# Loop order and semaphore waits of the layer-0 QKV projection on the tensor engine

A Trainium2 kernel in raw Bass, reviewed for correctness before it was run.

## The reference

~~~python
import numpy as np
import jax
import jax.numpy as jnp
def _softmax(x, axis=-1):
    return jax.nn.softmax(x, axis=axis)
def _gelu(x):
    return jax.nn.gelu(x, approximate=True)
def _silu(x):
    return jax.nn.silu(x)
def _sigmoid(x):
    return jax.nn.sigmoid(x)
def _layernorm(x, axis=-1, eps=1e-05):
    m = jnp.mean(x, axis=axis, keepdims=True)
    v = jnp.var(x, axis=axis, keepdims=True)
    return (x - m) / jnp.sqrt(v + eps)
def _scatter_add(tgt, idx, src, axis=0):
    return tgt.at[idx].add(src)
def _segment_sum(src, seg, n):
    return jax.ops.segment_sum(src, seg, n)
kernel_name = 'mk_recurrent_d2_jaxref_r8_aeaab0'
def setup_inputs(seed: int=0):
    np.random.seed(seed)
    _w = jnp.asarray
    def _L0_attn_setup():
        import jax, jax.numpy as jnp
        import numpy as np
        HIDDEN = 256
        N_HEADS = 16
        N_KV_HEADS = 4
        HEAD_DIM = HIDDEN // N_HEADS
        ROPE_THETA = 10000.0
        B, S = (1, 256)
        def _apply_rope(x, position_ids, theta=ROPE_THETA):
            b, s, h, hd = x.shape
            dim_half = hd // 2
            inv_freq = 1.0 / theta ** (jnp.arange(0, dim_half, 2, dtype=jnp.float32) / dim_half)
            freqs = position_ids[:, :, None].astype(jnp.float32) * inv_freq[None, None, :]
            cos = jnp.cos(freqs)[:, :, None, :]
            sin = jnp.sin(freqs)[:, :, None, :]
            x_rot = x[..., :dim_half].reshape(b, s, h, dim_half // 2, 2)
            x0, x1 = (x_rot[..., 0], x_rot[..., 1])
            rotated = jnp.stack([x0 * cos - x1 * sin, x0 * sin + x1 * cos], axis=-1)
            rotated = rotated.reshape(b, s, h, dim_half)
            return jnp.concatenate([rotated, x[..., dim_half:]], axis=-1)
        key = jax.random.key(seed)
        k0, k1, k2, k3, k4 = jax.random.split(key, 5)
        std = 0.02
        return {'hidden_states': jax.random.normal(k0, (B, S, HIDDEN), dtype=jnp.float32), 'Wq': jax.random.normal(k1, (HIDDEN, N_HEADS * HEAD_DIM), dtype=jnp.float32) * std, 'Wk': jax.random.normal(k2, (HIDDEN, N_KV_HEADS * HEAD_DIM), dtype=jnp.float32) * std, 'Wv': jax.random.normal(k3, (HIDDEN, N_KV_HEADS * HEAD_DIM), dtype=jnp.float32) * std, 'Wo': jax.random.normal(k4, (HIDDEN, HIDDEN), dtype=jnp.float32) * std}
    _L0_attn_in = _L0_attn_setup()
    def _L0_ffn_setup():
        import jax, jax.numpy as jnp
        import numpy as np
        HIDDEN = 256
        INTER = 1024
        BATCH, LOCAL_SEQ = (2, 512)
        key = jax.random.key(seed)
        k1, k2, k3 = jax.random.split(key, 3)
        h_shard = jax.random.normal(k1, (BATCH, LOCAL_SEQ, HIDDEN), dtype=jnp.float32)
        w_gate_up = jax.random.normal(k2, (2 * INTER, HIDDEN), dtype=jnp.float32) * 0.02
        w_down = jax.random.normal(k3, (HIDDEN, INTER), dtype=jnp.float32) * 0.02
        return {'h_shard': h_shard, 'w_gate_up': w_gate_up, 'w_down': w_down}
    _L0_ffn_in = _L0_ffn_setup()
    def _L1_attn_setup():
        import jax, jax.numpy as jnp
        import numpy as np
        ROPE_THETA = 10000.0
        def rope(t, rot_dim):
            S = t.shape[-2]
            half = rot_dim // 2
            inv_freq = 1.0 / ROPE_THETA ** (jnp.arange(0, rot_dim, 2, dtype=jnp.float32) / rot_dim)
            freqs = jnp.arange(S, dtype=jnp.float32)[:, None] * inv_freq[None, :]
            freqs = jnp.repeat(freqs, 2, axis=-1)
            cos, sin = (jnp.cos(freqs), jnp.sin(freqs))
            t_rot, t_pass = (t[..., :rot_dim], t[..., rot_dim:])
            x = t_rot.reshape(*t_rot.shape[:-1], half, 2)
            rh = jnp.stack([-x[..., 1], x[..., 0]], axis=-1).reshape(t_rot.shape)
            t_rot = t_rot * cos + rh * sin
            return jnp.concatenate([t_rot, t_pass], axis=-1)
        def feature_map(x):
            norm = jnp.sqrt(jnp.sum(x * x, axis=-1, keepdims=True))
            return x / jnp.maximum(norm, 1e-12)
        key = jax.random.key(seed)
        kx, kwi, kwo = jax.random.split(key, 3)
        B, S, D = (8, 512, 256)
        scale = 0.02
        return {'X': jax.random.normal(kx, (B, S, D), dtype=jnp.float32), 'W_in': jax.random.normal(kwi, (3 * D, D), dtype=jnp.float32) * scale, 'b_in': jnp.zeros((3 * D,), dtype=jnp.float32), 'W_out': jax.random.normal(kwo, (D, D), dtype=jnp.float32) * scale, 'b_out': jnp.zeros((D,), dtype=jnp.float32)}
    _L1_attn_in = _L1_attn_setup()
    def _L1_ffn_setup():
        import jax, jax.numpy as jnp
        import numpy as np
        H, I, E = (256, 512, 8)
        B, S = (2, 256)
        key = jax.random.key(seed)
        ks = jax.random.split(key, 5)
        scale = 0.02
        return {'hidden_states': jax.random.normal(ks[0], (B, S, H), dtype=jnp.float32), 'router_w': jax.random.normal(ks[1], (H, E), dtype=jnp.float32) * scale, 'gate_w': jax.random.normal(ks[2], (E, H, I), dtype=jnp.float32) * scale, 'up_w': jax.random.normal(ks[3], (E, H, I), dtype=jnp.float32) * scale, 'down_w': jax.random.normal(ks[4], (E, I, H), dtype=jnp.float32) * scale}
    _L1_ffn_in = _L1_ffn_setup()
    _d = {'L0_attn_hidden_states': _L0_attn_in['hidden_states'], 'L0_attn_Wq': _L0_attn_in['Wq'], 'L0_attn_Wk': _L0_attn_in['Wk'], 'L0_attn_Wv': _L0_attn_in['Wv'], 'L0_attn_Wo': _L0_attn_in['Wo'], 'L0_ffn_w_gate_up': _L0_ffn_in['w_gate_up'], 'L0_ffn_w_down': _L0_ffn_in['w_down'], 'L1_attn_W_in': _L1_attn_in['W_in'], 'L1_attn_b_in': _L1_attn_in['b_in'], 'L1_attn_W_out': _L1_attn_in['W_out'], 'L1_attn_b_out': _L1_attn_in['b_out'], 'L1_ffn_router_w': _L1_ffn_in['router_w'], 'L1_ffn_gate_w': _L1_ffn_in['gate_w'], 'L1_ffn_up_w': _L1_ffn_in['up_w'], 'L1_ffn_down_w': _L1_ffn_in['down_w']}
    _x0 = _d['L0_attn_hidden_states']
    _d['L0_attn_hidden_states'] = jax.random.normal(jax.random.fold_in(jax.random.key(seed), 1), (2, 512, 256), dtype=_x0.dtype)
    del _x0
    return _d
def reference(L0_attn_hidden_states, L0_attn_Wq, L0_attn_Wk, L0_attn_Wv, L0_attn_Wo, L0_ffn_w_gate_up, L0_ffn_w_down, L1_attn_W_in, L1_attn_b_in, L1_attn_W_out, L1_attn_b_out, L1_ffn_router_w, L1_ffn_gate_w, L1_ffn_up_w, L1_ffn_down_w):
    def _L0_attn_ref(hidden_states, Wq, Wk, Wv, Wo):
        import jax, jax.numpy as jnp
        import numpy as np
        HIDDEN = 256
        N_HEADS = 16
        N_KV_HEADS = 4
        HEAD_DIM = HIDDEN // N_HEADS
        ROPE_THETA = 10000.0
        B, S = (1, 256)
        def _apply_rope(x, position_ids, theta=ROPE_THETA):
            b, s, h, hd = x.shape
            dim_half = hd // 2
            inv_freq = 1.0 / theta ** (jnp.arange(0, dim_half, 2, dtype=jnp.float32) / dim_half)
            freqs = position_ids[:, :, None].astype(jnp.float32) * inv_freq[None, None, :]
            cos = jnp.cos(freqs)[:, :, None, :]
            sin = jnp.sin(freqs)[:, :, None, :]
            x_rot = x[..., :dim_half].reshape(b, s, h, dim_half // 2, 2)
            x0, x1 = (x_rot[..., 0], x_rot[..., 1])
            rotated = jnp.stack([x0 * cos - x1 * sin, x0 * sin + x1 * cos], axis=-1)
            rotated = rotated.reshape(b, s, h, dim_half)
            return jnp.concatenate([rotated, x[..., dim_half:]], axis=-1)
        b, s, _ = hidden_states.shape
        groups = N_HEADS // N_KV_HEADS
        q = (hidden_states @ Wq).reshape(b, s, N_HEADS, HEAD_DIM)
        k = (hidden_states @ Wk).reshape(b, s, N_KV_HEADS, HEAD_DIM)
        v = (hidden_states @ Wv).reshape(b, s, N_KV_HEADS, HEAD_DIM)
        position_ids = jnp.broadcast_to(jnp.arange(s)[None, :], (b, s))
        q = _apply_rope(q, position_ids)
        k = _apply_rope(k, position_ids)
        if groups > 1:
            k = jnp.repeat(k, groups, axis=2)
            v = jnp.repeat(v, groups, axis=2)
        scale = 1.0 / jnp.sqrt(jnp.float32(HEAD_DIM))
        scores = jnp.einsum('bshd,bthd->bhst', q, k) * scale
        attn = jax.nn.softmax(scores, axis=-1)
        out = jnp.einsum('bhst,bthd->bshd', attn, v)
        out = out.reshape(b, s, HIDDEN)
        return out @ Wo
    def _L0_ffn_ref(h_shard, w_gate_up, w_down):
        import jax, jax.numpy as jnp
        import numpy as np
        HIDDEN = 256
        INTER = 1024
        BATCH, LOCAL_SEQ = (2, 512)
        batch, local_seq, hidden = h_shard.shape
        gate_up = jnp.einsum('bsh,oh->bso', h_shard, w_gate_up)
        gate, up = jnp.split(gate_up, 2, axis=-1)
        h = jax.nn.silu(gate) * up
        out = jnp.einsum('bsi,hi->bsh', h, w_down)
        return out
    def _L1_attn_ref(X, W_in, b_in, W_out, b_out):
        import jax, jax.numpy as jnp
        import numpy as np
        ROPE_THETA = 10000.0
        def rope(t, rot_dim):
            S = t.shape[-2]
            half = rot_dim // 2
            inv_freq = 1.0 / ROPE_THETA ** (jnp.arange(0, rot_dim, 2, dtype=jnp.float32) / rot_dim)
            freqs = jnp.arange(S, dtype=jnp.float32)[:, None] * inv_freq[None, :]
            freqs = jnp.repeat(freqs, 2, axis=-1)
            cos, sin = (jnp.cos(freqs), jnp.sin(freqs))
            t_rot, t_pass = (t[..., :rot_dim], t[..., rot_dim:])
            x = t_rot.reshape(*t_rot.shape[:-1], half, 2)
            rh = jnp.stack([-x[..., 1], x[..., 0]], axis=-1).reshape(t_rot.shape)
            t_rot = t_rot * cos + rh * sin
            return jnp.concatenate([t_rot, t_pass], axis=-1)
        def feature_map(x):
            norm = jnp.sqrt(jnp.sum(x * x, axis=-1, keepdims=True))
            return x / jnp.maximum(norm, 1e-12)
        D = X.shape[-1]
        QKV = jnp.einsum('bsd,ed->bse', X, W_in) + b_in
        Q, K, V = jnp.split(QKV, 3, axis=-1)
        rot_dim = D // 2
        Q = rope(Q, rot_dim)
        K = rope(K, rot_dim)
        A = jnp.sum(feature_map(K) * V, axis=-2)
        Y = A[:, None, :] * Q
        Y = jnp.einsum('bsd,ed->bse', Y, W_out) + b_out
        return Y + X
    def _L1_ffn_ref(hidden_states, router_w, gate_w, up_w, down_w):
        import jax, jax.numpy as jnp
        import numpy as np
        H, I, E = (256, 512, 8)
        B, S = (2, 256)
        hidden_shape = hidden_states.shape
        x = hidden_states.reshape(-1, hidden_shape[-1])
        route = jax.nn.sigmoid(x @ router_w)
        max_ind = jnp.argmax(route, axis=1)
        max_prob = jnp.take_along_axis(route, max_ind[:, None], axis=1)
        out = jnp.zeros_like(x)
        num_experts = gate_w.shape[0]
        for e in range(num_experts):
            mask = (max_ind == e)[:, None]
            h = jax.nn.silu(x @ gate_w[e]) * (x @ up_w[e])
            out = out + jnp.where(mask, h @ down_w[e], 0.0)
        out = out * max_prob
        return out.reshape(hidden_shape)
    x = L0_attn_hidden_states
    xn = _layernorm(x, axis=-1)
    s = _L0_attn_ref(xn, L0_attn_Wq, L0_attn_Wk, L0_attn_Wv, L0_attn_Wo)
    g = _silu(_L0_ffn_ref(xn, L0_ffn_w_gate_up, L0_ffn_w_down))
    x = x + s * g
    xn = _layernorm(x, axis=-1)
    s = _L1_attn_ref(xn, L1_attn_W_in, L1_attn_b_in, L1_attn_W_out, L1_attn_b_out)
    g = _silu(_L1_ffn_ref(xn, L1_ffn_router_w, L1_ffn_gate_w, L1_ffn_up_w, L1_ffn_down_w))
    x = x + s * g
    return x
_drawn_inputs = setup_inputs
def setup_inputs(seed=0):
    import zlib
    import numpy as np
    out = dict(_drawn_inputs(seed))
    spreads = {'L1_attn_b_in': (0.0, 0.8), 'L1_attn_b_out': (0.0, 0.8)}
    factors = {'L0_attn_Wq': 8.0,
     'L0_attn_Wk': 8.0,
     'L0_attn_Wv': 8.0,
     'L0_attn_Wo': 8.0,
     'L0_ffn_w_gate_up': 8.0,
     'L0_ffn_w_down': 8.0,
     'L1_attn_W_in': 8.0,
     'L1_attn_W_out': 8.0,
     'L1_ffn_router_w': 8.0,
     'L1_ffn_gate_w': 7.611,
     'L1_ffn_up_w': 7.553,
     'L1_ffn_down_w': 7.551}
    for name, (base, spread) in spreads.items():
        noise = np.random.default_rng([zlib.crc32(name.encode()), seed]).standard_normal(out[name].shape)
        drawn = base * np.exp(spread * noise) if base else spread * noise
        out[name] = jnp.asarray(drawn.astype(out[name].dtype))
    for name, factor in factors.items():
        out[name] = (out[name] * factor).astype(out[name].dtype)
    return out
~~~

## The kernel before

This version passed the check below.

Parts that the change does not touch are left out, as marked.

~~~python
from contextlib import ExitStack
import numpy as np
import concourse.bass as bass
from concourse import mybir
ALU = mybir.AluOpType
ACT = mybir.ActivationFunctionType
F32 = mybir.dt.float32
BF16 = mybir.dt.bfloat16
F32R = mybir.dt.float32r
I32 = mybir.dt.int32
AX = mybir.AxisListType.X
P = 128
B, S, D = 2, 512, 256
TOK = B * S
NT = TOK // P
TB = S // P
KD = D // P
HEADS, KVH, HD = 16, 4, 16
GR = HEADS // KVH
QKH = HEADS + KVH
INTER = 1024
NI = INTER // P
E, EI = 8, 512
KE = EI // P
EW = 2 * KD * EI + KE * D
MT = TOK // P + E - 1
SLOTS = MT * P
SPLIT = 3
WARM_UP = 14
ROWS_WARM, TILE_WARM, SUM_WARM = 14, 10, 0
NSTACK = 6
KS = NSTACK * HD
KM = KS + SPLIT
RW = D + 4
TOKEN_COL, PROB_COL = D, D + 1
XR = TOK // P
FIRST_EXPERTS = 3
SURE = TOK // P
VW = 32
QK_AT = 8192 + 2048 + NI * S
WGU_AT = 4096
LN_EPS = 1e-5
UNITS = B * KVH
STEPS = UNITS * TB
ROT = D // 2
# ... lines 46 to 88 left out
SCORES_OF = ((0, 4), (4, 9), (9, 13), (13, 16))
SLACK, AHEAD = 3, 16
class Clock:
    PE = {"prob": .22, "score": .22, "values": .9, "stack_T": .45, "gate": .65, "up": .65, "down": .43, "heads_norm": .43, "max_rows": .22,
          "attn_T": .43, "wo": 1.7, "wo_half": 1.7, "rows_T": .43, "logits": 3.4}
    AFTER = .07
    ROWS_MOVED = 3.7
# ... lines 96 to 251 left out
def two_gated_blocks(nc, x_in, wqkv_in, wo_in, wgu_in, wdn_in, win_in, bin_in, wout_in, bout_in,
# ... lines 253 to 256 left out
    xs_dram = nc.dram_tensor("slot_rows", (SLOTS, RW), F32, kind="Internal").ap()
    y_dram = nc.dram_tensor("expert_results", (TOK, D), F32, kind="Internal").ap()
    with ExitStack() as ctx:
        def sb(name, shape, dt=F32):
            return ctx.enter_context(nc.sbuf_tensor(name, shape, dt))
        def sem(name):
            return ctx.enter_context(nc.semaphore(name))
        def two_views(name, shape, parts):
            with nc.sbuf_tensor(name, shape, F32) as whole:
# ... lines 266 to 358 left out
        ps = ctx.enter_context(nc.psum_tensor("ps", [P, 8, 512], F32))
# ... lines 360 to 362 left out
        names = ("acol_psum acol_ready act_step attn_T_ready branch_free branch_psum branch_ready const_loaded "
# ... lines 364 to 366 left out
                 "out_ready parts_done parts_in pool_step prob_ready product_done product_ready qT_psum qT_ready qk_copied qkv1_psum "
                 "qkv1_ready qkv_psum results_stored rope_q rows_T rows_norm scattered score_ready slots "
                 "slots_copied slots_emptied stack_T stack_copied stack_copied2 std_ready tanh_done tile_experts "
                 "up_free up_ready v_copied values_done vone wdn_loaded wgu_loaded wo_loaded wo_ready "
                 "wqkv_loaded wsc_ready x1_part xnT_psum xnT_ready xsT_ready xs_T y_half y_ready y_tanh ").split()
        s = {n: sem(n) for n in names}
        row_sem = [sem(f"max_rows_moved{a}") for a in range(2)]
# ... lines 374 to 548 left out
        def _(pool):
# ... lines 550 to 560 left out
            def lower_rows(b):
                for k in range(KD):
                    pool.wait_ge(s["x_high_ready"], KD * b + k + 1)
                    pool.wait_ge(s["qkv_psum"], TB * (b + 1))
                    xk = xnT[:, k, S * b:S * b + S]
                    nc.gpsimd.tensor_tensor(x_low(b, k), xk, x_high(b, k).bitcast(F32), ALU.subtract).then_inc(s["x_low_ready"], 1)
# ... lines 567 to 617 left out
        def _(act):
# ... lines 619 to 629 left out
            for k in range(KD):
                act.wait_ge(s["xnT_psum"], k + 1)
                nc.scalar.activation(xnT[:, k, 0:S], ps[:, k, :], ACT.Copy).then_inc(s["xnT_ready"], 1)
            def projections(b):
                lo = 4 - 4 * b
                act.wait_ge(s["qkv_psum"], TB * (b + 1))
                for c in range(2):
                    nc.scalar.activation(qk[:, TB * b + 2 * c:TB * b + 2 * c + 2, :], ps[:, lo + 2 * c:lo + 2 * c + 2, 0:QKH * HD],
# ... lines 638 to 644 left out
            def round_rows(b, k):
                act.wait_ge(s["xnT_ready"], KD * (b + 1))
                nc.scalar.activation(x_high(b, k), xnT[:, k, S * b:S * b + S], ACT.Copy).then_inc(s["x_high_ready"], 1)
            act.wait_ge(s["wgu_loaded"], 16)
# ... lines 649 to 773 left out
        def _(dve):
# ... lines 775 to 807 left out
            for k in range(KD):
                dve.wait_ge(s["xnT_psum"], KD + k + 1)
                nc.vector.tensor_copy(xnT[:, k, S:2 * S], ps[:, KD + k, :]).then_inc(s["xnT_ready"], 1)
            def qkv1_bias(j):
                dve.wait_ge(s["qkv1_psum"], j + 1)
# ... lines 813 to 884 left out
                                                   ).then_inc(free_sem[bk], 1)
                elif kind == "hidden":
                    c = it[1]
                    b, i = divmod(c, NI)
                    bk, n = bank_use[("gate", c)]
                    dve.wait_ge(free_sem[bk], n + 1)
                    dve.wait_ge(s["up_ready"], c + 1)
                    if b and i == 0:
                        dve.wait_ge(s["down_ready"], TB * b)
                    bk, n = bank_use[("up", c)]
                    nc.vector.tensor_tensor(hT[:, i, :], gated[:, c % 2, :], ps[:, bk, :], ALU.mult).then_inc(free_sem[bk], 1)
                    dve.wait_ge(free_sem[bk], n + 1)
                elif kind == "down" and it[2] == NI - 1:
                    j = it[1]
                    dve.wait_ge(s["down_tanh"], j + 1)
                    if j == 0:
                        dve.wait_ge(s["parts_done"], B)
                    bk, n = bank_use[("down", j)]
                    nc.vector.scalar_tensor_tensor(gx[:, j, :], gated[:, j % 2, 0:D], 1.0, ps[:, bk, 0:D], ALU.add, ALU.mult
                                                   ).then_inc(free_sem[bk], 1)
                elif kind == "heads_out":
                    u = it[1]
                    dve.wait_ge(s["values_done"], TB * (u + 1))
                    if u:
                        dve.wait_ge(s["heads_T"], u)
                    nc.vector.tensor_copy(oTs, ps[:, 4, :]).then_inc(s["heads_copied"], 1)
                elif kind == "heads_norm":
                    u = it[1]
                    b, g = divmod(u, KVH)
                    o4 = misc.rearrange("p (t h c) -> p t h c", t=TB, h=GR)
                    dve.wait_ge(s["heads_T"], u + 1)
                    r = rsum[:].rearrange("p (t h o) -> p t h o", t=TB, o=1)
                    chain(nc.vector.reciprocal(r, o4[:, :, :, HD:HD + 1]))
                    if g == 0 and b:
                        dve.wait_ge(s["attn_T_ready"], KD * b)
                    nc.vector.tensor_tensor(an[:, :, 64 * g:64 * g + 64].rearrange("p t (h c) -> p t h c", h=GR),
                                            o4[:, :, :, 0:HD], r.to_broadcast([P, TB, GR, HD]), ALU.mult).then_inc(s["misc_free"], 1)
                elif kind == "wo":
                    _, b, c = it
                    n = TB // 2 * b + c
                    j = TB * b + 2 * c
                    dve.wait_ge(s["wo_ready"], n + 1)
                    for a in (0, 1):
                        bk, k_ = bank_use[("down", j + a)]
                        dve.wait_ge(free_sem[bk], k_ + 1)
                    t = gx[:, j:j + 2, :].rearrange("p j n -> p (j n)")
                    xx = x[:, j:j + 2, :].rearrange("p j n -> p (j n)")
                    bank, read, value = place(it)
                    nc.vector.tensor_tensor(t, t, bank, ALU.mult).then_inc(read, 1)
                    dve.wait_ge(read, value)
                    nc.vector.scalar_tensor_tensor(xx, t, 0.25, xx, ALU.mult, ALU.add).then_inc(s["x1_part"], 1)
                elif kind == "qkv1" and it[2] == 2 and it[1] != 1:
                    qkv1_bias(it[1])
                elif kind == "rope1":
                    rope1(it[1])
                elif kind == "routing_start":
                    dve.wait_ge(s["late_loaded"], 32)
                    nc.vector.tensor_copy(xn[:, :, TOKEN_COL:TOKEN_COL + 1].bitcast(I32), const("token").rearrange("p (j o) -> p j o", o=1))
                    nc.vector.memset(xn[:, :, PROB_COL + 1:RW], 0.0)
                    chain(nc.vector.memset(tanh_g[:, 1, 0:14 * E * 4], 0.0))
            lg = small[:, 0, 0:NT * E]
            l3 = lg.rearrange("p (j e) -> p j e", j=NT)
            oh3 = onehot[:, 0:NT * E].rearrange("p (j e) -> p j e", j=NT)
            desc = const("desc").rearrange("p (o e) -> p o e", o=1).to_broadcast([P, NT, E])
            maxp3 = xn[:, :, PROB_COL:PROB_COL + 1]
            t8 = nres[:, 0, 0:NT]
            t83 = t8.rearrange("p (j o) -> p j o", o=1)
            dve.wait_ge(*place(("logits", B - 1))[1:])
            chain(nc.vector.tensor_scalar_add(lg, lg, 1.0))
            chain(nc.vector.reciprocal(lg, lg))
            chain(nc.vector.tensor_reduce(maxp3, l3, AX, ALU.max))
            chain(nc.vector.tensor_tensor(l3, l3, maxp3.to_broadcast([P, NT, E]), ALU.is_ge))
            nc.vector.tensor_scalar_mul(maxp3, maxp3, 0.25)
            chain(nc.vector.tensor_tensor(l3, l3, desc, ALU.mult))
            chain(nc.vector.tensor_reduce(t83, l3, AX, ALU.max))
            chain(nc.vector.tensor_tensor(oh3, desc, t83.to_broadcast([P, NT, E]), ALU.is_equal))
            for level in range(2):
                chain(nc.vector.tensor_tensor(before_tile(level + 1), before_tile(level), before_tile(level, 1 << level), ALU.add))
            nc.vector.tensor_tensor(before_tile(3), before_tile(2), before_tile(2, 4), ALU.add).then_inc(s["onehot"], 1)
            qkv1_bias(TB)
            cnt = small[:, 2, 0:72]
            tot = small[:, 2, 64:72]
            dve.wait_ge(s["counts"], 1)
            chain(nc.vector.tensor_copy(cnt, ps[:, 5, 0:72]))
            big = lg.rearrange("p (e k) -> p e k", e=E)
            tiles = nres[:, 0, 0:8]
            base = nres[:, 0, 8:16]
            end = nres[:, 1, 0:8]
            chain(nc.vector.tensor_tensor(big, tot.rearrange("p (e o) -> p e o", o=1).to_broadcast([P, E, NT]),
                                          const("full").rearrange("p (o k) -> p o k", o=1).to_broadcast([P, E, NT]), ALU.is_gt))
            chain(nc.vector.tensor_reduce(tiles.rearrange("p (e o) -> p e o", o=1), big, AX, ALU.add))
            chain(nc.vector.tensor_tensor(big, const("lower").rearrange("p (e k) -> p e k", e=E),
                                          tiles.rearrange("p (o k) -> p o k", o=1).to_broadcast([P, E, E]), ALU.mult))
            chain(nc.vector.tensor_reduce(base.rearrange("p (e o) -> p e o", o=1), big, AX, ALU.add))
            nc.vector.tensor_tensor(end, base, tiles, ALU.add)
            chain(nc.vector.tensor_scalar_mul(base, base, float(P)))
            c3 = cnt[:, 0:64].rearrange("p (j e) -> p j e", j=NT)
            chain(nc.vector.tensor_tensor(l3, c3, base.rearrange("p (o e) -> p o e", o=1).to_broadcast([P, NT, E]), ALU.add))
            chain(nc.vector.tensor_tensor(l3, l3, oh3, ALU.mult))
            t8b = rsum[:, 0:NT]
            chain(nc.vector.tensor_reduce(t8b.rearrange("p (j o) -> p j o", o=1), l3, AX, ALU.add))
            nc.vector.tensor_copy(smi[:], t8b).then_inc(s["slots"], 1)
            te = tanh_g[:, 0, 0:MT * E].rearrange("p (i e) -> p i e", i=MT)
            tr = tanh_g[:, 0, 256:256 + MT]
            chain(nc.vector.tensor_tensor(te, const("tile_id").rearrange("p (i o) -> p i o", o=1).to_broadcast([P, MT, E]),
                                          end.rearrange("p (o e) -> p o e", o=1).to_broadcast([P, MT, E]), ALU.is_ge))
            chain(nc.vector.tensor_reduce(tr.rearrange("p (i o) -> p i o", o=1), te, AX, ALU.add))
            nc.vector.tensor_scalar_min(tile_e[:], tr, float(E - 1))
            nc.vector.tensor_copy(tiles_n[:], end[:, E - 1:E]).then_inc(s["tile_experts"], 1)
            def sum_tiles(b):
                dve.wait_ge(s["kv_ready"], b + 1)
                j0 = TB * b
                chain(nc.vector.tensor_scalar_mul(kv[:, j0, :], kv[:, j0, :], st1[:, 4, j0:j0 + 1]))
                for j in range(j0 + 1, j0 + TB):
                    ins = nc.vector.scalar_tensor_tensor(kv[:, j0, :], kv[:, j, :], st1[:, 4, j:j + 1], kv[:, j0, :], ALU.mult, ALU.add)
                    if j < j0 + TB - 1:
                        chain(ins)
                ins.then_inc(s["kv_summed"], 1)
            def scaled_output(b):
                dve.wait_ge(s["acol_psum"], b + 1)
                nc.vector.tensor_copy(acol[:, KD * b:KD * b + KD], ps[:, 7 if b else 5, 0:KD]).then_inc(s["acol_ready"], 1)
                dve.wait_ge(s["acol_ready"], b + 1)
                for k in range(KD):
                    nc.vector.tensor_scalar_mul(wsc[:, b, k, :], wout[:, k, :], acol[:, KD * b + k:KD * b + k + 1]).then_inc(s["wsc_ready"], 1)
            def branch(c):
                two = lambda a: a[:, 2 * c:2 * c + 2, 0:D]
                bank = ps[:, branch_bank[c], :].rearrange("p (j n) -> p j n", j=2)
                dve.wait_ge(s["branch_psum"], c + 1)
                nc.vector.tensor_tensor(two(gx), bank, bout_b.rearrange("p (o n) -> p o n", o=1).to_broadcast([P, 2, D]), ALU.add
                                        ).then_inc(s["branch_free"], 1)
                dve.wait_ge(s["branch_free"], c + 1)
                nc.vector.tensor_tensor(two(gx), two(gx), two(xn), ALU.add).then_inc(s["branch_ready"], 1)
            qkv1_bias(TB + 1)
            qkv1_bias(TB + 2)
            dve.wait_ge(s["norm_ready"], 1)
            sum_tiles(0)
            qkv1_bias(TB + 3)
            scaled_output(0)
            rope1(1)
            branch(0)
            branch(1)
            def result(k):
                dve.wait_ge(s["e_down"], k + 1)
                if k >= 2:
                    dve.wait_ge(y_store[k % 2], 16 * (k // 2))
                nc.vector.tensor_scalar_mul(ysb[:, k % 2, :], ps[:, 6, 0:D], slot_row(k, PROB_COL, PROB_COL + 1)).then_inc(s["y_half"], 1)
                dve.wait_ge(s["y_tanh"], k + 1)
                nc.vector.scalar_tensor_tensor(ysb[:, k % 2, :], ytanh, 1.0, ysb[:, k % 2, :], ALU.add, ALU.mult).then_inc(s["y_ready"], 1)
            def tile(i):
                dve.wait_ge(s["e_tanh"], i + 1)
                if i >= 2:
                    dve.wait_ge(s["hm_T"], i - 1)
                nc.vector.scalar_tensor_tensor(gated[:, i % 2, :], tanh_g[:, i % 2, :], 1.0, ps[:, i % 2, :], ALU.add, ALU.mult
                                               ).then_inc(s["e_gated"], 1)
                dve.wait_ge(s["e_gated"], i + 1)
                dve.wait_ge(s["e_up"], i + 1)
                nc.vector.tensor_tensor(hm[:, i % 2, :], gated[:, i % 2, :], ps[:, 2 + i % 2, :], ALU.mult).then_inc(s["e_h"], 1)
                if i:
                    result(i - 1)
            for i in range(SURE):
                tile(i)
                for kind, n in side_work(i):
                    if kind == "norm":
                        key_norms(n, dve, nc.vector, chain)
                        sum_tiles(n)
                    elif kind == "sum":
                        scaled_output(n)
                    elif kind == "branch":
                        branch(n)
            n_tiles = dve.value_load(tiles_n[0:1, 0:1], min_val=SURE, max_val=MT)
            tiles_from(dve, n_tiles, SURE, tile, lambda i: result(i - 1))
            def total(q):
                if q == NT // 2 - 1:
                    dve.wait_ge(s["product_ready"], 1)
                else:
                    dve.wait_ge(s["product_done"], q + 1)
                nc.vector.tensor_tensor(x[:, 2 * q:2 * q + 2, :], ya[:, 2 * q:2 * q + 2, :], x[:, 2 * q:2 * q + 2, :], ALU.add
                                        ).then_inc(s["out_ready"], 1)
            for q in range(NT // 2):
                if q < NT // 2 - 1:
                    dve.wait_ge(result_sem[q], 16)
                    nc.vector.tensor_tensor(ya[:, 2 * q:2 * q + 2, :], yg[:, 2 * q:2 * q + 2, :], gx[:, 2 * q:2 * q + 2, :], ALU.mult
                                            ).then_inc(s["product_done"], 1)
                if q:
                    total(q - 1)
            total(NT // 2 - 1)
        @block.tensor
        def _(pe):
            def keep_warm(n, bank):
                for _ in range(n):
                    nc.tensor.transpose(ps[:, bank, 0:P], ident, ident)
            pe.wait_ge(s["const_loaded"], 16)
            keep_warm(WARM_UP, 7)
            for b in range(B):
                for t in range(TB):
                    pe.wait_ge(s["rows_norm"], TB * b + t + 1)
                    for k in range(KD):
                        last = nc.tensor.transpose(ps[:, KD * b + k, P * t:P * t + P], xn[:, TB * b + t, P * k:P * k + P], ident)
                        if t == TB - 1:
                            last.then_inc(s["xnT_psum"], 1)
                pe.wait_ge(s["xnT_ready"], KD * (b + 1))
                if b == 0:
                    pe.wait_ge(s["wqkv_loaded"], 16)
                for t in range(TB):
                    j = TB * b + t
                    for k in range(KD):
                        last = nc.tensor.matmul(ps[:, 4 - 4 * b + t, 0:384], xnT[:, k, P * j:P * j + P], wqkv[:, k, :],
                                                start=k == 0, stop=k == KD - 1)
                    last.then_inc(s["qkv_psum"], 1)
            pe.wait_ge(s["qk_copied"], 2)
            pe.wait_ge(s["v_copied"], 1)
            pe.wait_ge(s["wgu_loaded"], 16)
            pe.wait_ge(s["identb_ready"], 1)
            def misc_bank(it):
                if misc_use.get(it):
                    pe.wait_ge(s["misc_free"], misc_use[it])
            def wo_product(b, c, a, k, bank):
                at_ = P * (2 * c + a)
                return nc.tensor.matmul(bank[:, D * a:D * a + D], anT[:, k, at_:at_ + P], wo[:, k, :],
                                        start=k == 0 and a == 0, stop=k == KD - 1 and a == 1)
            def qkv(j, part):
                bank = qkv1_bank(j)
                if part:
                    pass
                elif j == 0:
                    pe.wait_ge(s["layer1_loaded"], 64)
                    for bk in (6, 7):
                        pe.wait_ge(free_sem[bk], uses[bk])
                elif j == 1:
                    pe.wait_ge(s["exp_done"], GR * STEPS)
                    pe.wait_ge(s["heads_copied"], UNITS)
                elif j == 3:
                    pe.wait_ge(s["qkv1_copied"], 1)
                else:
                    pe.wait_ge(s["qkv1_ready"], biased(j - 2))
                for lo, hi, a, k in (((0, 512, 0, 0),), ((0, 512, 0, 1),), ((512, 768, 1, 0), (512, 768, 1, 1)))[part]:
                    last = nc.tensor.matmul(bank[:, a, 0:hi - lo], xnT[:, k, P * j:P * j + P], win[:, k, lo:hi],
                                            start=k == 0, stop=k == KD - 1)
                if part == 2:
                    last.then_inc(s["qkv1_psum"], 1)
            for it in plan:
                kind = it[0]
                if kind == "stack_T":
                    _, b, c = it
                    n = stack_order.index(c) if b == 0 else 10 + c
                    if b == 0 and n == 0 or b and c == 0:
                        pe.wait_ge(s["parts_done"], b + 1)
                        pe.wait_ge(s["slots_copied"], 3 * (b + 1))
                    if b:
                        misc_bank(it)
                    elif n >= 4:
                        pe.wait_ge(s["stack_copied2" if n % 2 else "stack_copied"], (n - 4) // 2 + 1)
                    elif n == 2:
                        pe.wait_ge(s["qk_copied"], 2 * B)
                        pe.wait_ge(s["v_copied"], B)
                    src, _ = stacked(b, c, n)
                    for a in range(2):
                        for t in range(TB):
                            at_ = (a * TB + t) * P
                            last = nc.tensor.transpose(src[:, at_:at_ + P], stack[:, QKH * t + 2 * c + a, :], identb[:])
                    last.then_inc(s["stack_T"], 1)
                elif kind == "rows_T":
                    _, b, k = it
                    bank = place(it)[0]
                    pe.wait_ge(s["rows_norm"], NT + TB * (b + 1))
                    misc_bank(it)
                    for t in range(TB):
                        last = nc.tensor.transpose(bank[:, P * t:P * t + P], xn[:, TB * b + t, P * k:P * k + P], ident)
                    last.then_inc(s["rows_T"], 1)
                elif kind == "logits":
                    b = it[1]
                    if b == 0:
                        pe.wait_ge(s["late_loaded"], 32)
                    bank = place(it)[0]
                    if bank is misc:
                        pe.wait_ge(*place(("rows_T", b, KD - 1))[1:])
                    for k in range(KD):
                        pe.wait_ge(*place(("rows_T", b, k))[1:])
                        for t in range(TB):
                            j = TB * b + t
                            last = nc.tensor.matmul(bank[:, E * t:E * t + E], xnT[:, k, P * j:P * j + P], router[:, k, :],
                                                    start=k == 0 and t == 0, stop=k == KD - 1 and t == TB - 1)
                    last.then_inc(s["logits"], 1)
                elif kind == "score":
                    m = it[1]
                    b, g, hh, t = score_at(m)
                    if m == 0:
                        pe.wait_ge(s["stack_copied"], 5)
                        pe.wait_ge(s["stack_copied2"], 5)
                        pe.wait_ge(s["vone"], 3)
                    if m == 16 * KVH:
                        pe.wait_ge(s["misc_free"], misc_use[("stack_T", 1, 9)] + 1)
                    if m >= 2:
                        pe.wait_ge(s["max_done"], m - 1)
                    nc.tensor.matmul(ps[:, m % 2, :], qs[0:KS, b, GR * g + hh, P * t:P * t + P], ks[0:KS, b, g, :],
                                     start=True, stop=True).then_inc(s["score_ready"], 1)
                elif kind == "max_rows":
                    u = it[1]
                    pe.wait_ge(s["mparts_ready"], u + 1)
                    misc_bank(it)
                    for t in range(TB):
                        last = nc.tensor.transpose(miscb[0:SPLIT * GR, P * t:P * t + P],
                                                   mparts[:, t, :, :].rearrange("p a h -> p (a h)"), identb[:])
                    last.then_inc(s["mrow_psum"], 1)
                elif kind == "prob":
                    _, n, hh = it
                    u, t = divmod(n, TB)
                    b, g = divmod(u, KVH)
                    if n == 0 and hh < 2:
                        pe.wait_ge(free_sem[2 + hh], 1)
                    if t == 0 and hh == 0:
                        pe.wait_ge(row_sem[u % 2], 48 * (u // 2 + 1))
                    q = GR * n + hh
                    if q >= 2:
                        pe.wait_ge(s["exp_done"], q - 1)
                    nc.tensor.matmul(ps[:, 2 + hh % 2, :], ks[0:KM, b, g, P * t:P * t + P], qs[0:KM, b, GR * g + hh, :],
                                     start=True, stop=True).then_inc(s["prob_ready"], 1)
                elif kind == "values":
                    n = it[1]
                    u, t = divmod(n, TB)
                    b, g = divmod(u, KVH)
                    pe.wait_ge(s["exp_done"], GR * (n + 1))
                    if t == 0 and u:
                        pe.wait_ge(s["heads_copied"], u)
                    for hh in range(GR):
                        last = nc.tensor.matmul(ps[VW * hh:VW * hh + VW, 4, :], vaug[:, TB * b + t, g, :], probs[:, n % 2, hh, :],
                                                start=t == 0, stop=t == TB - 1)
                    last.then_inc(s["values_done"], 1)
                elif kind == "heads_norm":
                    u = it[1]
                    pe.wait_ge(s["heads_copied"], u + 1)
                    misc_bank(it)
                    for t in range(TB):
                        last = nc.tensor.transpose(misc[:, P * t:P * t + P], oTs[:, P * t:P * t + P], ident)
                    last.then_inc(s["heads_T"], 1)
                elif kind == "attn_T":
                    _, b, k = it
                    bank = place(it)[0]
                    g = (KVH // KD) * (k + 1) - 1 if b == B - 1 else KVH - 1
                    pe.wait_ge(s["misc_free"], misc_use[("heads_norm", KVH * b + g)] + 1)
                    misc_bank(it)
                    for t in range(TB):
                        last = nc.tensor.transpose(bank[:, P * t:P * t + P], an[:, t, P * k:P * k + P], ident)
                    last.then_inc(s["attn_T_ready"], 1)
                elif kind == "wo_half":
                    b = it[1]
                    pe.wait_ge(*place(("attn_T", b, 0))[1:])
                    pe.wait_ge(s["max_done"], 16 * UNITS)
                    for c in range(TB // 2):
                        for a in range(2):
                            wo_product(b, c, a, 0, place(("wo", b, c))[0])
                elif kind == "wo":
                    _, b, c = it
                    pe.wait_ge(*place(("attn_T", b, KD - 1))[1:])
                    pe.wait_ge(s["wo_loaded"], 16)
                    misc_bank(it)
                    for a in range(2):
                        for k in range(1 if b == B - 1 else 0, KD):
                            last = wo_product(b, c, a, k, place(it)[0])
                    last.then_inc(s["wo_ready"], 1)
                elif kind == "qkv1":
                    qkv(it[1], it[2])
                elif kind in ("gate", "up"):
                    _, c, k = it
                    b, i = divmod(c, NI)
                    bk, n = bank_use[(kind, c)]
                    if k == 0 and n:
                        pe.wait_ge(free_sem[bk], n)
                    half = int(kind == "up")
                    if c == 0:
                        pe.wait_ge(s["w_low_ready"], weight_pieces.index((k, INTER * half)) + 1)
                    if i == 0:
                        pe.wait_ge(s["x_low_ready"], KD * b + k + 1)
                    col = P * i + INTER * half
                    w_parts = [w_high(k, col, col + P), w_low(k, col, col + P)]
                    x_parts = [x_high(b, k), x_low(b, k)]
                    for n_, (w_, x_) in enumerate(((0, 0), (0, 1), (1, 0))):
                        ins = nc.tensor.matmul(ps[:, bk, :], w_parts[w_], x_parts[x_], start=k == 0 and n_ == 0, stop=k == KD - 1 and n_ == 2)
                    if k == KD - 1:
                        ins.then_inc(s[kind + "_ready"], 1)
                elif kind == "down":
                    _, j, i = it
                    bk, n = bank_use[("down", j)]
                    if i == 0:
                        pe.wait_ge(free_sem[bk], n)
                        if j == 0:
                            pe.wait_ge(s["wdn_loaded"], 16)
                    if j % TB == 0:
                        up_bank, n_up = bank_use[("up", NI * (j // TB) + i)]
                        pe.wait_ge(free_sem[up_bank], n_up + 1)
                    ins = nc.tensor.matmul(ps[:, bk, 0:D], hT[:, i, P * (j % TB):P * (j % TB) + P], wdn[:, i, :],
                                           start=i == 0, stop=i == NI - 1)
                    if i == NI - 1:
                        ins.then_inc(s["down_ready"], 1)
            def whole_qkv(j):
                for part in range(3):
                    qkv(j, part)
            whole_qkv(TB)
            whole_qkv(TB + 1)
            pe.wait_ge(s["onehot"], 1)
            nc.tensor.matmul(ps[:, 5, 0:NT * E + E], const("before"), onehot, start=True, stop=False)
            nc.tensor.matmul(ps[:, 5, 0:NT * E + E], const("ones"), before_tile(3), start=False, stop=True).then_inc(s["counts"], 1)
            whole_qkv(TB + 2)
            def rows_T(i):
                pe.wait_ge(x_sem[i % XR], 16 * (i // XR + 1))
                if i:
                    pe.wait_ge(s["xsT_ready"], i)
                for k in range(KD):
                    last = nc.tensor.transpose(ps[:, 4, P * k:P * k + P], slot_row(i, P * k, P * k + P), ident)
# ... lines 1294 to 1390 left out
def kernel(**inputs):
# ... lines 1392 to 1415 left out
    args = [nc.dram_tensor(f"in_{n}", v.shape, mybir.dt.from_np(v.dtype), kind="ExternalInput").ap() for n, v in arrays.items()]
    out = nc.dram_tensor("out_x", (P, NT, D), F32, kind="ExternalOutput").ap()
# ... lines 1418 to 1422 left out
~~~

## The change

The QKV projection for each batch used to wait until both halves of the transposed normalised rows had been copied out of PSUM. The new version makes the contraction half `k` the outer loop and waits only for that half, with `pe.wait_ge(s["xnT_ready"], KD * b + k + 1)`. The four token tiles' first-half matmuls can then run while the second half is still being evacuated. Each tile keeps its own bank as its accumulation group, and `qkv_psum` is still raised once per tile, after its last matmul.

~~~diff
--- before.py
+++ after.py
@@ -1081,17 +1081,18 @@
                     for k in range(KD):
                         last = nc.tensor.transpose(ps[:, KD * b + k, P * t:P * t + P], xn[:, TB * b + t, P * k:P * k + P], ident)
                         if t == TB - 1:
                             last.then_inc(s["xnT_psum"], 1)
-                pe.wait_ge(s["xnT_ready"], KD * (b + 1))
                 if b == 0:
                     pe.wait_ge(s["wqkv_loaded"], 16)
-                for t in range(TB):
-                    j = TB * b + t
-                    for k in range(KD):
+                for k in range(KD):
+                    pe.wait_ge(s["xnT_ready"], KD * b + k + 1)
+                    for t in range(TB):
+                        j = TB * b + t
                         last = nc.tensor.matmul(ps[:, 4 - 4 * b + t, 0:384], xnT[:, k, P * j:P * j + P], wqkv[:, k, :],
                                                 start=k == 0, stop=k == KD - 1)
-                    last.then_inc(s["qkv_psum"], 1)
+                        if k == KD - 1:
+                            last.then_inc(s["qkv_psum"], 1)
             pe.wait_ge(s["qk_copied"], 2)
             pe.wait_ge(s["v_copied"], 1)
             pe.wait_ge(s["wgu_loaded"], 16)
             pe.wait_ge(s["identb_ready"], 1)
~~~

## The check

The check is the build for the chip, then a run in the instruction-level simulator with its race detector on. The run must end, and the outputs must be finite and agree with the reference within bounds. The ways it can end:

A. it passes
B. a data race: two accesses to the same memory (SBUF, PSUM or DRAM) that nothing orders, a PSUM bank conflict among them
C. a semaphore race: a wait that different increments can meet, or an increment or clear that is not ordered with a wait and can change what the wait sees
D. deadlock or hang: instructions wait on each other for ever, whether the build finds the cycle, the simulator stops, or the run times out
E. NaN or inf turns up in an output or on the way
F. wrong values: finite, but they differ from the reference by more than the check allows
G. a read of memory that was never written or still holds another tile's data, or an access out of bounds
H. the build refuses the kernel: no space, an operand or instruction that the hardware rules do not allow, or a check of the builder such as low-precision accumulation
I. the chip stops the program with an error

## The review, before the run

**Bank reuse in batch 1 (highest risk).** `P=128`, `S=512`, `TB=4` and `KD=2`.
- Transposes go to `ps[:, KD * b + k, ...]`: banks 0 and 1 for b=0, banks 2 and 3 for b=1.
- Projections go to `ps[:, 4 - 4 * b + t, 0:384]`: banks 4 to 7 for b=0, banks 0 to 3 for b=1.

So batch 1's outputs for t=2 and t=3 land in the banks that hold batch 1's own transposes.

The vector engine evacuates those banks with `nc.vector.tensor_copy(xnT[:, k, S:2 * S], ps[:, KD + k, :])`. Bank 2 raises `xnT_ready` to 3 and bank 3 raises it to 4.

The old wait was `KD * (b + 1)` = 4, which covered both copies before any matmul. The old line therefore guarded two things: the operand in `xnT`, and the release of banks 2 and 3.

Trip b=1, k=0 after the change:
- The wait is for 2·1+0+1 = 3, so only the bank 2 copy is known to be complete.
- t=0 writes bank 0 and t=1 writes bank 1. The scalar engine's copies of both ended before count 2, so these are safe.
- t=2 writes bank 2, which count 3 covers.
- t=3 writes bank 3, columns 0:384, with `start=True`. The copy of bank 3 is ordered against this write only by count 4, and the tensor engine waits for 4 only at k=1, after this matmul.

`xnT_psum` ≥ 4 orders the transposes before the copy, but nothing orders the copy before the matmul. This is an unordered write after read on the same bytes. It is also a tensor-engine write against a vector-engine read of one bank and quadrant, which the Trainium skill's PSUM page describes as a collision that the hardware does not arbitrate.

**Could timing hide it?** The copy costs roughly (120+512)/0.96 ≈ 660 ns. Three preceding matmuls of 384 columns take about 480 ns warm at one pass each, and longer if fp32 needs several passes. The values may well come out right in a simulated run. That is no ordering, and a detector that follows semaphore edges reports it regardless.

**Batch 0.** Outputs go to banks 4 to 7 while the scalar engine reads banks 0 and 1, so they are disjoint. Bank 7 was used earlier only by `keep_warm`, on the same engine. At k=0 the wait is for 1, and the scalar engine's first increment follows its write of `xnT[:, 0, 0:S]`. The operand is safe.

**Operands in batch 1.** Count 3 covers `xnT[:, 0, S:2S]` and count 4 covers `xnT[:, 1, S:2S]`. Both reads are safe; the destination bank is the problem.

**Semaphore counts.** `xnT_ready` gets two increments from the scalar engine and then two from the vector engine. The vector ones need `xnT_psum` ≥ 3, which the tensor engine raises only after it has passed `xnT_ready` ≥ 2. Values 1 to 4 therefore have one meaning each. `qkv_psum` still rises four times per batch, in t order, each after that tile's k=1 matmul, so waits at `TB * (b + 1)` still mean what they did.

**Accumulation groups.** Four groups are now open at once, in four different banks. Each `start` at k=0 clears only its own bank, and k=1 accumulates. This is safe.

**Deadlock.** Each copy waits only for transposes issued before the projection matmuls. No cycle appears.

**Shapes, dtypes, numerics.** Slices and summation order per output are unchanged. No new uninitialised read appears; `wqkv_loaded` is still awaited before the first matmul.

**Least trust:** the t=3, k=0 matmul of batch 1 into bank 3. Making batch 1 wait for count 4 before it touches that bank would close it.

Chances: A 6%, B 90%, C 1%, D 0.5%, E 0.5%, F 1%, G 0.5%, H 0.3%, I 0.2%.

Forecast: B.

## The result

The version failed with a data race.

~~~text
PsumBankConflict: PSUM bank conflict (core 0): PE WRITE(ps) and the earlier DVE READ(ps) both use PSUM bank 3, partitions 0-31, and nothing orders them: the earlier instruction is DVE instruction #51 and engine PE is only synchronized with DVE instructions through #50. Two engines may not access one 2048-byte PSUM bank within the same 32-partition quadrant at the same time, reads included and whether or not their bytes overlap (here partitions 0-127 on DVE and 0-127 on PE): the bank is one single-ported RAM per partition and the hardware does not arbitrate. On trn2 the NEFF runs to completion and NRT reports TRAINIUM_NC_ERROR_TYPE_PSUM_COLLISION (NRT_EXEC_COMPLETED_WITH_ERR, code 1004), a colliding read can return corrupted data and a colliding Activation or DVE write is mostly dropped; measured for every pairing of a PE write, an Activation read or write and a DVE read or write in one block, clean across quadrants and across banks. Order the two with a semaphore wait, or put them on different banks. (neuron-cc's scheduler fences such pairs, in a pass concourse does not run; Tile serializes the accesses to each PSUM bank.)
Prior Instruction I-1300 : DVE TensorCopy wait:S[xnT_psum]>=4 out=[dt.float32@xnT_set+1536:[[2048, 128], [1, 512]]] in=[dt.float32@ps_set+1536:[[4096, 128], [1, 512]]]  update:S[xnT_ready]++1
Current Instruction I-2397 :  PE Matmult out=[dt.float32@ps_set+1536:[[4096, 128], [1, 384]]] in=[dt.float32@wl0_set:[[1280, 128], [1, 384]], dt.float32@xnT_set+896:[[2048, 128], [1, 128]]] start_tensor_calc=True stop_tensor_calc=False tile_size=(128, 128) tile_position=(0, 0) 
~~~

## The repair

A later version passed the same check. Against the failing version:

~~~diff
--- before.py
+++ after.py
@@ -1079,19 +1079,19 @@
                 for t in range(TB):
                     pe.wait_ge(s["rows_norm"], TB * b + t + 1)
                     for k in range(KD):
                         last = nc.tensor.transpose(ps[:, KD * b + k, P * t:P * t + P], xn[:, TB * b + t, P * k:P * k + P], ident)
                         if t == TB - 1:
                             last.then_inc(s["xnT_psum"], 1)
                 if b == 0:
                     pe.wait_ge(s["wqkv_loaded"], 16)
                 for k in range(KD):
-                    pe.wait_ge(s["xnT_ready"], KD * b + k + 1)
+                    pe.wait_ge(s["xnT_ready"], k + 1 if b == 0 else B * KD)
                     for t in range(TB):
                         j = TB * b + t
                         last = nc.tensor.matmul(ps[:, 4 - 4 * b + t, 0:384], xnT[:, k, P * j:P * j + P], wqkv[:, k, :],
                                                 start=k == 0, stop=k == KD - 1)
                         if k == KD - 1:
                             last.then_inc(s["qkv_psum"], 1)
             pe.wait_ge(s["qk_copied"], 2)
             pe.wait_ge(s["v_copied"], 1)
             pe.wait_ge(s["wgu_loaded"], 16)
~~~

## Why

**The fault.** The old line `pe.wait_ge(s["xnT_ready"], KD * (b + 1))` stood before every projection matmul of a batch. It did two jobs: it showed that the operand halves were in `xnT`, and that the PSUM banks they were copied from were free. The change kept the first job and lost part of the second.

In batch 1 the transposes write `ps[:, KD * b + k, ...]`, which is banks 2 and 3. The projection writes `ps[:, 4 - 4 * b + t, 0:384]`, which for b=1 is banks 0 to 3. The output for t=3 therefore goes to the bank that holds the k=1 transposes.

**The order of events.**
- The vector engine runs `nc.vector.tensor_copy(xnT[:, k, S:2 * S], ps[:, KD + k, :])` for k=0 and then k=1. The first reads bank 2 and raises `xnT_ready` to 3; the second reads bank 3 and raises it to 4.
- At b=1, k=0 the tensor engine waits for `KD * b + k + 1` = 3.
- It then issues t=0, 1, 2 and 3 with no further wait. The wait for 4 comes only at k=1.

The message fits this trip. The matmul reads `xnT_set+896`, and 896 = 128·7, so j=7: b=1, t=3, first half. It has `start_tensor_calc=True`, which means k=0. It writes `ps_set+1536`, and 1536 = 3·512, which is bank 3. The earlier DVE copy waits for `S[xnT_psum]>=4`, reads the same bank and writes `xnT_set+1536`, which is 1024 + 512: the k=1 half from column 512. The statement that PE is synchronised only through #50 while the copy is #51 agrees with a wait for 3 where 4 was needed.

The operand of this matmul was ready. The hazard is a write after read on its destination, and the bytes overlap in columns 0:384.

**The repair.** One line changes: the wait becomes `k + 1 if b == 0 else B * KD`. For b=1 it asks for 4 at k=0, so both copies have ended before any batch 1 projection matmul. This restores the order itself, so it is a cure and does not merely quiet the check.

For b=0 the waits are 1 and 2, the same values as in the failing version. Batch 0 projects into banks 4 to 7 while bank 1 may still be being copied, so it keeps the finer wait safely. The overlap is given up only in batch 1.

**What is not at fault by itself.** The k-outer loop, the four accumulation groups open in four separate banks, and the increment of `qkv_psum` under `if k == KD - 1` all stay in the version that passed. So does the position of the `wqkv_loaded` wait.

A narrower cure would keep the wait for 3 at k=0 and ask for 4 only before t=3 of that pass, since t=0 to 2 use banks 0 to 2. Not run.

**Not settled.** No timing is shown, so how often the copy and the matmul would really overlap is unknown. The failing run gives no output values either.

## On a chip

It can do harm on a chip whenever the copy and the matmul overlap in time, or the matmul comes first. The Trainium skill's page "PSUM — Partial Sum Buffer" says the hardware does not arbitrate accesses that overlap: the run ends with status 1004 and a colliding read mostly returns wrong data, which here would corrupt the second half of batch 1's rows in `xnT`. That harm rests on the page and the tool's message; whether the two would actually meet in this kernel is not shown.

## The review in hindsight

The review was right in cause, place and letter. The deciding step was to list the destination banks per batch beside the transpose banks, and then to ask which count releases each one: "The copy of bank 3 is ordered against this write only by count 4, and the tensor engine waits for 4 only at k=1, after this matmul." Seeing that the old wait "guarded two things" is what separates this from an operand check, which passes for every trip. It also kept timing apart from ordering, and its suggestion that batch 1 wait for count 4 is the order the repair restores.

One point in the timing paragraph stays open. Its own figures, about 660 ns for the copy against about 480 ns for three warm matmuls, put the start of the fourth matmul inside the copy if both begin at count 3. They therefore do not separate the two accesses, and whether the values "may well come out right in a simulated run" was not shown. The forecast did not depend on this.

## What to carry to other kernels

When a wait is split or loosened, list everything the old wait ordered: the operands it made ready and also the buffers it showed to be free. Compute the destination bank of every matmul on every trip and find the wait that proves its last reader has finished. Do this for each batch separately, because a bank formula such as `4 - 4 * b + t` can be disjoint from the source banks in one batch and overlap them in the next.
